# A change to a kernel

A Trainium2 kernel in Tile for eight cores. Each change is traced through the code before it is run; then its result is given, and at the end why.

## The inputs

From the reference program:

~~~python
kernel_name = 'mk_seq_preln_d1_jaxref_r4_123956'
~~~

The reference program's inputs, by name, type and shape, before any split over the cores:

~~~text
L0_attn_hidden_states: bfloat16 [2, 2048, 256]
L0_attn_Wq: bfloat16 [256, 256]
L0_attn_bq: bfloat16 [256]
L0_attn_Wqa: bfloat16 [256, 16]
L0_attn_bqa: bfloat16 [16]
L0_attn_Wk: bfloat16 [256, 256]
L0_attn_bk: bfloat16 [256]
L0_attn_Wka: bfloat16 [256, 16]
L0_attn_bka: bfloat16 [16]
L0_attn_Wt: bfloat16 [256, 256]
L0_attn_bt: bfloat16 [256]
L0_ffn_norm_weight: bfloat16 [256]
L0_ffn_router_w: bfloat16 [8, 256]
L0_ffn_sw1: bfloat16 [256, 1024]
L0_ffn_sb1: bfloat16 [1024]
L0_ffn_sw2: bfloat16 [1024, 256]
L0_ffn_sb2: bfloat16 [256]
L0_ffn_ew1: bfloat16 [8, 256, 1024]
L0_ffn_eb1: bfloat16 [8, 1024]
L0_ffn_ew2: bfloat16 [8, 1024, 256]
L0_ffn_eb2: bfloat16 [8, 256]
~~~

## The kernel

This version passes the check below.

~~~python
from contextlib import ExitStack
from concourse import mybir
from concourse.replica_groups import get_cc_xor_peer_info
import concourse.bass as bass
bf = mybir.dt.bfloat16
f32 = mybir.dt.float32
i16 = mybir.dt.int16
i32 = mybir.dt.int32
u32 = mybir.dt.uint32
ALU = mybir.AluOpType
ACT = mybir.ActivationFunctionType
AX = mybir.AxisListType
ENG = mybir.EngineType
def input_shard_spec():
    return {"L0_attn_hidden_states": ("core_a", ("core_b", "hbm"), None)}
def kernel(tc, ins, outs):
    nc = tc.nc
    out = outs[0]
    G = [list(range(8))]
    V, S, P, T = nc.vector, nc.scalar, nc.gpsimd, nc.tensor
    pid = V.partition_id()
    b4 = V.snap((pid // 4) * 4, min_val=0, max_val=4)
    b4s = S.snap((S.partition_id() // 4) * 4, min_val=0, max_val=4)
    x_in = ins["L0_attn_hidden_states"]
    def after(late, early):
        tc.add_manual_dep(late.ins, early.ins.name,
                          mybir.DependencyInfo(mybir.DependencyClass.Sync, mybir.DependencyReason.DATA), reason="pace")
    with ExitStack() as es:
        cp = es.enter_context(tc.sbuf_pool(name="const", bufs=1))
        wp = es.enter_context(tc.sbuf_pool(name="wts", bufs=1))
        sp = es.enter_context(tc.sbuf_pool(name="work", bufs=1))
        pacc = es.enter_context(tc.psum_pool(name="pacc", bufs=1))
        pmm = es.enter_context(tc.psum_pool(name="pmm", bufs=1))
        psm = es.enter_context(tc.psum_pool(name="psm", bufs=1))
        es.enter_context(tc.manual_schedule(engines={ENG.PE, ENG.SP, ENG.DVE, ENG.Activation, ENG.Pool}))
        turn = {"mm": 0, "sm": 0, "g": 0, "xga": 0}
        def ring(pool, shape, dt, name, n):
            turn[name] += 1
            return pool.tile(shape, dt, name=name, tag=f"{name}{turn[name] % n}")
        def mm(shape, dt=f32):
            return ring(pmm, shape, dt, "mm", 4)
        def sm(shape, dt=f32):
            return ring(psm, shape, dt, "sm", 2)
        def wt(name, shape):
            return wp.tile(shape, bf, name=name)
        bj = cp.tile([128, 10], f32, name="bj")
        V.memset(bj[:], 0.0)
        V.tensor_copy(bj[:, 8:9], bj[:, bass.ds(b4, 1)])
        kd = "(k p) n -> p k n"
        xb = sp.tile([128, 4, 256], bf, name="xb")
        xsrc = x_in[0].rearrange("(p a) d -> p a d", a=4)
        Wq, Wk, Wt_ = wt("Wq", [128, 2, 256]), wt("Wk", [128, 2, 256]), wt("Wt", [128, 2, 256])
        Wqa, Wka = wt("Wqa", [128, 2, 16]), wt("Wka", [128, 2, 16])
        nc.sync.dma_start(out=xb[:, 0:2], in_=xsrc[:, 0:2])
        nc.scalar.dma_start(out=Wq[:], in_=ins["L0_attn_Wq"][:, :].rearrange(kd, p=128))
        nc.sync.dma_start(out=xb[:, 2:4], in_=xsrc[:, 2:4])
        nc.scalar.dma_start(out=Wqa[:], in_=ins["L0_attn_Wqa"][:, :].rearrange(kd, p=128))
        nc.sync.dma_start(out=Wk[:], in_=ins["L0_attn_Wk"][:, :].rearrange(kd, p=128))
        vecs = wt("vecs", [128, 4, 2])
        nc.sync.dma_start(out=Wka[:], in_=ins["L0_attn_Wka"][:, :].rearrange(kd, p=128))
        for i, n in enumerate(("L0_attn_bq", "L0_attn_bk", "L0_ffn_norm_weight", "L0_attn_bt")):
            nc.sync.dma_start(out=vecs[:, i], in_=ins[n][:].rearrange("(k p) -> p k", p=128))
        nc.sync.dma_start(out=Wt_[:], in_=ins["L0_attn_Wt"][:, :].rearrange(kd, p=128))
        rw, rows = wt("rw", [8, 256]), wt("rows", [128, 2, 256])
        P.memset(rows[:], 0.0)
        nc.sync.dma_start(out=rw[:], in_=ins["L0_ffn_router_w"][:, :])
        for i, n in enumerate(("L0_attn_bq", "L0_attn_bt")):
            nc.sync.dma_start(out=rows[i:i + 1, 0], in_=ins[n][:].unsqueeze(0))
        nc.sync.dma_start(out=rows[0:1, 1], in_=ins["L0_ffn_sb2"][:].unsqueeze(0))
        sb1, eb1, eb2 = wt("sb1", [128, 8]), wt("eb1", [128, 8, 8]), wt("eb2", [8, 256])
        sw1, sw2 = wt("sw1", [128, 2, 1024]), wt("sw2", [128, 8, 256])
        w2r = "(p m) n -> p m n"
        early = wp.tile([128, 4, 2048], bf, name="ew_early", tag="ew_early")
        ew1 = [early[:, 2 * e].rearrange("p (k n) -> p k n", k=2) for e in range(2)]
        ew2 = [early[:, 2 * e + 1].rearrange("p (m n) -> p m n", m=8) for e in range(2)]
        ew1 += [wt(f"ew1_{e}", [128, 2, 1024])[:] for e in range(2, 8)]
        ew2 += [wt(f"ew2_{e}", [128, 8, 256])[:] for e in range(2, 8)]
        def load_big(t, src, gate):
            after(nc.sync.dma_start(out=t, in_=src), gate)
        def load_expert(e, which, gate):
            if which == 1:
                load_big(ew1[e], ins["L0_ffn_ew1"][e].rearrange(kd, p=128), gate)
            else:
                load_big(ew2[e], ins["L0_ffn_ew2"][e].rearrange(w2r, m=8), gate)
        onesb = cp.tile([128, 128], bf, name="onesb")
        P.memset(onesb[:], 1.0)
        identb = cp.tile([128, 128], bf, name="identb")
        P.affine_select(out=identb[:], in_=onesb[:], compare_op=ALU.is_equal, fill=0.0, base=0,
                        pattern=[[-1, 128]], channel_multiplier=1)
        cneg = cp.tile([128, 256], bf, name="cneg")
        P.memset(cneg[:], -1.0 / 256.0)
        Cm = cp.tile([128, 2, 256], bf, name="Cm")
        P.affine_select(out=Cm[:], in_=cneg[:].unsqueeze(1).to_broadcast([128, 2, 256]), compare_op=ALU.not_equal,
                        fill=255.0 / 256.0, base=0, pattern=[[128, 2], [-1, 256]], channel_multiplier=1)
        expo = cp.tile([128, 4], f32, name="expo")
        P.memset(expo[:], -0.5)
        mone = cp.tile([128, 4], f32, name="mone")
        P.memset(mone[:], -1.0)
        onesf = cp.tile([128, 128], f32, name="onesf")
        P.memset(onesf[:], 1.0)
        warm = cp.tile([128, 1], f32, name="warm")
        S.activation(warm[:], onesb[:, 0:1], ACT.Exp)
        S.copy(bj[:, 9:10], bj[:, bass.ds(b4s, 1)])
        st = sp.tile([128, 4, 6], f32, name="st")
        mv = sp.tile([128, 4, 2], f32, name="mv")
        rs1 = sp.tile([128, 4], f32, name="rs1")
        xT = sp.tile([128, 2, 512], bf, name="xT")
        def tr_w(W):
            pt = mm([128, 2, 256], bf)
            for ki in range(2):
                for ko in range(2):
                    T.transpose(pt[:, ko, ki * 128:(ki + 1) * 128], W[:, ki, ko * 128:(ko + 1) * 128], identb[:])
            return pt
        def center(W, transposed):
            pt = mm([128, 2, 256])
            for j in range(2):
                for k in range(2):
                    if transposed:
                        T.matmul(pt[:, j], lhsT=W[:, k, j * 128:(j + 1) * 128], rhs=Cm[:, k], start=(k == 0), stop=(k == 1))
                    else:
                        T.matmul(pt[:, j], lhsT=Cm[:, k, j * 128:(j + 1) * 128], rhs=W[:, k], start=(k == 0), stop=(k == 1))
            return pt
        def wtile(name):
            return wp.tile([128, 2, 256], bf, name=name)
        def proj(Wc, a, pt):
            for k in range(2):
                T.matmul(pt[:], lhsT=xT[:, k, a * 128:(a + 1) * 128], rhs=Wc[:, k], start=(k == 0), stop=(k == 1))
        def stats(a):
            V.bn_stats(out=st[:, a], in_=xb[:, a])
            V.bn_aggr(out=mv[:, a], in_=st[:, a])
        def xT_half(h):
            pt = mm([128, 2, 256], bf)
            for a in range(2):
                for k in range(2):
                    T.transpose(pt[:, k, a * 128:(a + 1) * 128], xb[:, 2 * h + a, k * 128:(k + 1) * 128], identb[:])
            return pt
        def warm_pe(n):
            pt = mm([128, 128])
            for _ in range(n):
                T.matmul(pt[:], lhsT=onesb[:], rhs=onesb[:], start=True, stop=True)
        warm_pe(17)
        p0 = xT_half(0)
        S.copy(xT[:, :, 0:256], p0[:])
        pWqT = center(Wq, True)
        WqTc = wtile("WqTc")
        S.copy(WqTc[:], pWqT[:])
        p1 = xT_half(1)
        ve1 = sp.tile([128, 4], f32, name="ve1")
        def bn(a):
            V.bn_stats(out=st[:, a], in_=xb[:, a])
        def ag(a):
            V.bn_aggr(out=mv[:, a], in_=st[:, a])
        bn(0)
        bn(1)
        ag(0)
        bn(2)
        ag(1)
        bn(3)
        ag(2)
        ag(3)
        V.tensor_scalar(out=ve1[:], in0=mv[:, :, 1], scalar1=1e-5, scalar2=None, op0=ALU.add)
        P.tensor_tensor(out=rs1[:], in0=ve1[:], in1=expo[:], op=ALU.pow)
        V.tensor_copy(xT[:, :, 256:512], p1[:])
        hm0 = cp.tile([128, 2, 16], f32, name="hm0")
        hm = cp.tile([128, 2, 16], f32, name="hm")
        P.affine_select(out=hm0[:], in_=onesf[:, :32].rearrange("p (k h) -> p k h", k=2), compare_op=ALU.is_ge, fill=0.0, base=0,
                        pattern=[[128, 2], [-16, 16]], channel_multiplier=1)
        P.affine_select(out=hm[:], in_=hm0[:], compare_op=ALU.is_ge, fill=0.0, base=15,
                        pattern=[[-128, 2], [16, 16]], channel_multiplier=-1)
        warm_pe(3)
        pf = sm([128, 2, 16])
        for ki in range(2):
            for ko in range(2):
                T.matmul(pf[:, ki], lhsT=WqTc[:, ko, ki * 128:(ki + 1) * 128], rhs=Wqa[:, ko], start=(ko == 0), stop=(ko == 1))
        Wqq = sp.tile([128, 2, 16], bf, name="Wqq")
        V.tensor_scalar(out=Wqq[:], in0=pf[:], scalar1=0.25, scalar2=None, op0=ALU.mult)
        pWqc = center(Wq, False)
        Wqc = wtile("Wqc")
        S.copy(Wqc[:], pWqc[:])
        triu = cp.tile([128, 128], bf, name="triu")
        P.affine_select(out=triu[:], in_=onesb[:], compare_op=ALU.is_gt, fill=0.0, base=0,
                        pattern=[[1, 128]], channel_multiplier=-1)
        iot = cp.tile([128, 256], i16, name="iot")
        P.iota(iot[:], pattern=[[1, 256]], base=0, channel_multiplier=0)
        reset = cp.tile([128, 4, 8], f32, name="reset")
        P.memset(reset[:], 1.0)
        P.memset(reset[:, :, 0:1], 0.0)
        xt = [sp.tile([128, 2, 512], bf, name=f"xt{a}") for a in range(4)]
        for a in range(4):
            P.memset(xt[a][:, :, 256:512], 0.0)
        io8 = cp.tile([128, 8, 8], f32, name="io8")
        P.iota(io8[:], pattern=[[0, 8], [1, 8]], base=0, channel_multiplier=0, allow_small_or_imprecise_dtypes=True)
        def score_mm(LT, W):
            ps = sm([128, 4, 16])
            for a in range(4):
                for k in range(2):
                    T.matmul(ps[:, a], lhsT=LT[:, k, a * 128:(a + 1) * 128], rhs=W[:, k], start=(k == 0), stop=(k == 1))
            return ps
        def b4h(ap):
            return ap.unsqueeze(1).to_broadcast([128, 4, 16])
        def soft_max(ps, tag, fill1, fill2, fill3):
            sc = sp.tile([128, 4, 16], f32, name="sc" + tag)
            V.tensor_tensor(out=sc[:], in0=ps[:], in1=rs1[:].unsqueeze(2).to_broadcast([128, 4, 16]), op=ALU.mult)
            m16 = sp.tile([128, 16], bf, name="m16" + tag)
            V.tensor_reduce(out=m16[:], in_=sc[:].rearrange("p a h -> p h a"), axis=AX.X, op=ALU.max)
            pT = sm([16, 128], bf)
            T.transpose(pT[:], m16[:], identb[:])
            fill1()
            nm = sp.tile([16, 1], bf, name="nm" + tag)
            V.tensor_reduce(out=nm[:], in_=pT[:], axis=AX.X, op=ALU.max, negate=True)
            pa = sm([128, 2, 3, 16])
            T.matmul(pa[:, :, 2], lhsT=nm[:].to_broadcast([16, 128]), rhs=identb[:16, :16].unsqueeze(1).to_broadcast([16, 2, 16]), start=True, stop=True)
            fill2()
            d = sp.tile([128, 4, 16], f32, name="d" + tag)
            V.tensor_tensor(out=d[:], in0=sc[:], in1=b4h(pa[:, 0, 2]), op=ALU.add)
            E = sp.tile([128, 4, 16], bf, name="E" + tag)
            S.activation(E[:], d[:], ACT.Exp)
            fill3()
            return E, pa
        def pool_send(E, pa, tok, tag):
            for j in range(2):
                for a in range(4):
                    T.matmul(pa[:, j, 0], lhsT=tok[:, a, j * 128:(j + 1) * 128], rhs=E[:, a], start=(a == 0), stop=(a == 3))
            for a in range(4):
                T.matmul(pa[:, :, 1], lhsT=onesb[:], rhs=E[:, a].unsqueeze(1).to_broadcast([128, 2, 16]), start=(a == 0), stop=(a == 3))
            t = sp.tile([128, 2, 3, 16], f32, name="t" + tag)
            V.tensor_tensor(out=t[:], in0=pa[:], in1=hm[:].unsqueeze(2).to_broadcast([128, 2, 3, 16]), op=ALU.mult)
            pay = sp.tile([128, 6], f32, name="pay" + tag)
            V.tensor_reduce(out=pay[:], in_=t[:].rearrange("p k j h -> p (k j) h"), axis=AX.X, op=ALU.add)
            al = sp.tile([128, 8, 6], f32, name="al" + tag)
            with tc.collective(replica_groups=G, shared_outs=[al[:]], sems=1) as cc:
                (recv,) = cc.sems
                inc = cc.remote_dma_broadcast_einops(al[:], pay[:], remote_sem=recv, repeat="R p f -> S p R f")
                cc.wait_inc(recv, inc, acquire=[al[:]])
            return al
        def combine(al, tag, scale=None):
            my = al[:, bass.ds(b4, 4), :].rearrange("p r (k j) -> p r k j", k=2)
            my_s = al[:, bass.ds(b4s, 4), :].rearrange("p r (k j) -> p r k j", k=2)
            M = sp.tile([128, 2], f32, name="M" + tag)
            first = V.tensor_reduce(out=M[:], in_=my[:, :, :, 2].rearrange("p r k -> p k r"), axis=AX.X, op=ALU.min)
            F2 = sp.tile([128, 4, 2], f32, name="F2" + tag)
            for k in range(2):
                S.activation(F2[:, :, k], my_s[:, :, k, 2], ACT.Exp, scale=-1.0, bias=M[:, k:k + 1])
            W = sp.tile([128, 4, 2, 2], f32, name="W" + tag)
            V.tensor_tensor(out=W[:], in0=my[:, :, :, 0:2], in1=F2[:].unsqueeze(3).to_broadcast([128, 4, 2, 2]), op=ALU.mult)
            R = sp.tile([128, 2, 2], f32, name="R" + tag)
            V.tensor_reduce(out=R[:], in_=W[:].rearrange("p r k j -> p k j r"), axis=AX.X, op=ALU.add)
            pr = sp.tile([128, 2], f32, name="pr" + tag)
            ri = sp.tile([128, 2], f32, name="ri" + tag)
            V.reciprocal(ri[:], R[:, :, 1])
            num = R[:, :, 0]
            if scale is not None:
                u = sp.tile([128, 2], f32, name="u" + tag)
                V.tensor_tensor(out=u[:], in0=num, in1=scale[:], op=ALU.mult)
                num = u[:]
            pr = sp.tile([128, 2], f32, name="pr" + tag)
            V.tensor_tensor(out=pr[:], in0=num, in1=ri[:], op=ALU.mult)
            return pr, first
        Qt = sp.tile([128, 4, 256], bf, name="Qt")
        Kt = sp.tile([128, 4, 256], bf, name="Kt")
        Wkc = wtile("Wkc")
        def evac_tok(eng, dst, a, pt):
            if eng is S:
                S.activation(dst[:, a], pt[:], ACT.Copy, scale=rs1[:, a:a + 1])
            else:
                V.tensor_scalar(out=dst[:, a], in0=pt[:], scalar1=rs1[:, a:a + 1], scalar2=None, op0=ALU.mult)
        ps = score_mm(xT, Wqq)
        pWkc = center(Wk, False)
        S.copy(Wkc[:], pWkc[:])
        def tok_tile(Wc, dst, a, eng):
            pt = mm([128, 256])
            proj(Wc, a, pt)
            return lambda: evac_tok(eng, dst, a, pt)
        late = []
        def fq1():
            tok_tile(Wqc, Qt, 0, S)()
            tok_tile(Wqc, Qt, 1, S)()
        def fq2():
            late.append(tok_tile(Wqc, Qt, 2, V))
            late.append(tok_tile(Wqc, Qt, 3, S))
        def fq3():
            for f in late:
                f()
        Eq, paq = soft_max(ps, "q", fq1, fq2, fq3)
        alq = pool_send(Eq, paq, Qt, "q")
        vecf = cp.tile([128, 4, 2], f32, name="vecf")
        V.tensor_copy(vecf[:], vecs[:])
        bqb = sp.tile([128, 2, 128], bf, name="bqb")
        btb = sp.tile([128, 2, 128], bf, name="btb")
        for k in range(2):
            P.tensor_scalar(out=bqb[:, k], in0=onesb[:], scalar1=vecf[:, 0, k:k + 1], scalar2=None, op0=ALU.mult)
            P.tensor_scalar(out=btb[:, k], in0=onesb[:], scalar1=vecf[:, 3, k:k + 1], scalar2=None, op0=ALU.mult)
        Wka25 = sp.tile([128, 2, 16], f32, name="Wka25")
        V.tensor_scalar(out=Wka25[:], in0=Wka[:], scalar1=0.25, scalar2=None, op0=ALU.mult)
        Wkab = sp.tile([128, 2, 16], f32, name="Wkab")
        V.tensor_tensor(out=Wkab[:], in0=Wka25[:], in1=vecf[:, 0].unsqueeze(2).to_broadcast([128, 2, 16]), op=ALU.mult)
        kT = sp.tile([128, 2, 512], bf, name="kT")
        for j in range(2):
            pt = mm([128, 512])
            for k in range(2):
                T.matmul(pt[:], lhsT=Wkc[:, k, j * 128:(j + 1) * 128], rhs=xT[:, k], start=(k == 0), stop=(k == 1))
            S.copy(kT[:, j], pt[:])
        pr1, g1 = combine(alq, "q")
        after(nc.sync.dma_start(out=sb1[:], in_=ins["L0_ffn_sb1"][:].rearrange("(p m) -> p m", m=8)), g1)
        after(nc.sync.dma_start(out=eb2[:], in_=ins["L0_ffn_eb2"][:, :]), g1)
        load_big(sw1[:], ins["L0_ffn_sw1"][:, :].rearrange(kd, p=128), g1)
        load_big(sw2[:], ins["L0_ffn_sw2"][:, :].rearrange(w2r, m=8), g1)
        Wa = sp.tile([128, 2, 16], bf, name="Wa")
        for k in range(2):
            V.scalar_tensor_tensor(out=Wa[:, k], in0=Wka25[:, k], scalar=pr1[:, k:k + 1], in1=Wkab[:, k], op0=ALU.mult, op1=ALU.add)
        for a in range(4):
            tok_tile(Wkc, Kt, a, S)()
        qT = sp.tile([128, 2, 512], bf, name="qT")
        def q_transposed(k):
            pt = mm([128, 512], bf)
            for a in range(4):
                T.transpose(pt[:, a * 128:(a + 1) * 128], Qt[:, a, k * 128:(k + 1) * 128], identb[:])
            S.activation(qT[:, k], pt[:], ACT.Identity, bias=vecf[:, 0, k:k + 1])
        q_transposed(0)
        warm_pe(6)
        ps = score_mm(kT, Wa)
        pq = sp.tile([128, 2], f32, name="pq")
        V.tensor_tensor(out=pq[:], in0=pr1[:], in1=vecf[:, 0], op=ALU.add)
        bkq = sp.tile([128, 2], f32, name="bkq")
        x1p = [pacc.tile([128, 2, 256], f32, name=f"x1p{h}") for h in range(2)]
        def x1(a):
            return x1p[a % 2][:, a // 2]
        def acc_mm(a, lhsT, rhs, start=False, stop=False):
            T.matmul(x1(a), lhsT=lhsT, rhs=rhs, start=start, stop=stop, skip_group_check=True)
        q_transposed(1)
        warm_pe(4)
        def fk1():
            for a in (0, 1):
                acc_mm(a, identb[:], xb[:, a], start=(a < 2))
            warm_pe(2)
        def fk2():
            for a in (2, 3):
                acc_mm(a, identb[:], xb[:, a], start=(a < 2))
            acc_mm(0, identb[:], Qt[:, 0])
        def fk3():
            V.tensor_tensor(out=bkq[:], in0=pq[:], in1=vecf[:, 1], op=ALU.mult)
        Ek, pak = soft_max(ps, "k", fk1, fk2, fk3)
        alk = pool_send(Ek, pak, Kt, "k")
        sb1f = cp.tile([128, 8], f32, name="sb1f")
        P.tensor_copy(sb1f[:], sb1[:])
        eoS = []
        for i in range(2):
            t = sp.tile([128, 2, 512], bf, name=f"eoS{i}")
            P.memset(t[:], 0.0)
            eoS.append(t)
        WqT, WtT = wtile("WqT"), wtile("WtT")
        p = tr_w(Wt_)
        S.copy(WtT[:], p[:])
        prw = sm([128, 2, 8], bf)
        for k in range(2):
            T.transpose(prw[:, k], rw[:, k * 128:(k + 1) * 128], identb[:8, :8])
        Rf = sp.tile([128, 2, 8], f32, name="Rf")
        V.tensor_tensor(out=Rf[:], in0=prw[:], in1=vecf[:, 2].unsqueeze(2).to_broadcast([128, 2, 8]), op=ALU.mult)
        def split(dst, src):
            V.tensor_copy(dst[:, :, 0:8], src)
            V.tensor_tensor(out=dst[:, :, 8:16], in0=src, in1=dst[:, :, 0:8], op=ALU.subtract)
        RH = sp.tile([128, 2, 16], bf, name="RH")
        split(RH, Rf[:])
        for a in range(4):
            if a:
                acc_mm(a, identb[:], Qt[:, a])
            acc_mm(a, onesb[:], rows[:, 0])
        p = tr_w(Wq)
        def hl_mm(dst, l0, l1, W):
            for i, (k, o) in enumerate(((0, 0), (1, 0), (0, 8), (1, 8))):
                T.matmul(dst, lhsT=(l0, l1)[k], rhs=W[:, k, o:o + 8], start=(i == 0), stop=(i == 3))
        pwr = sm([128, 2, 8])
        for j in range(2):
            hl_mm(pwr[:, j], WtT[:, 0, j * 128:(j + 1) * 128], WtT[:, 1, j * 128:(j + 1) * 128], RH)
        def s48(name):
            return sp.tile([128, 4, 8], f32, name=name)
        def s4(name):
            return sp.tile([128, 4], f32, name=name)
        def bc(ap):
            return ap.unsqueeze(2).to_broadcast([128, 4, 8])
        def be(ap):
            return ap.unsqueeze(1).to_broadcast([128, 4, 8])
        pb = sm([128, 6, 8])
        for a in range(4):
            sl = slice(a * 128, (a + 1) * 128)
            hl_mm(pb[:, a], xT[:, 0, sl], xT[:, 1, sl], RH)
        hl_mm(pb[:, 4], onesb[:], onesb[:], RH)
        hl_mm(pb[:, 5], btb[:, 0], btb[:, 1], RH)
        warm_pe(10)
        pr2, g2 = combine(alk, "k", pq)
        S.copy(WqT[:], p[:])
        load_expert(0, 1, g2)
        after(nc.sync.dma_start(out=eb1[:], in_=ins["L0_ffn_eb1"][:, :].rearrange("e (p m) -> p e m", m=8)), g2)
        load_expert(0, 2, g2)
        for e in range(1, 8):
            load_expert(e, 1, g2)
            load_expert(e, 2, g2)
        WtR = sp.tile([128, 2, 8], f32, name="WtR")
        S.copy(WtR[:], pwr[:])
        pk = sp.tile([128, 2], f32, name="pk")
        V.tensor_tensor(out=pk[:], in0=pr2[:], in1=bkq[:], op=ALU.add)
        Wts = sp.tile([128, 2, 256], bf, name="Wts")
        for k in range(2):
            V.tensor_scalar(out=Wts[:, k], in0=Wt_[:, k], scalar1=pk[:, k:k + 1], scalar2=None, op0=ALU.mult)
        RHm = sp.tile([128, 2, 8], f32, name="RHm")
        for k in range(2):
            V.scalar_tensor_tensor(out=RHm[:, k], in0=WtR[:, k], scalar=pk[:, k:k + 1], in1=Rf[:, k], op0=ALU.mult, op1=ALU.add)
        RM = sp.tile([128, 2, 16], bf, name="RM")
        for a in (0, 2, 1, 3):
            for k in range(2):
                acc_mm(a, qT[:, k, a * 128:(a + 1) * 128], Wts[:, k], stop=(k == 1))
        warm_pe(11)
        st2 = sp.tile([128, 4, 6], f32, name="st2")
        mv2 = [sp.tile([128, 2, 2], f32, name=f"mv2{h}") for h in range(2)]
        ve2 = [sp.tile([128, 2], f32, name=f"ve2{h}") for h in range(2)]
        fr2 = [sp.tile([128, 2], f32, name=f"fr2{h}") for h in range(2)]
        nb2 = [sp.tile([128, 1], f32, name=f"nb2{h}") for h in range(2)]
        fr, mean = s4("fr"), s4("mean")
        hh = [sp.tile([128, 256], bf, name=f"hh{a}") for a in range(4)]
        nT = [sp.tile([128, 512], bf, name=f"nT{k}") for k in range(2)]
        def bn2(a):
            V.bn_stats(out=st2[:, a], in_=x1(a))
        def ag2(a):
            V.bn_aggr(out=mv2[a // 2][:, a % 2], in_=st2[:, a])
        def var_done(h):
            V.tensor_scalar(out=ve2[h][:], in0=mv2[h][:, :, 1], scalar1=1.0 + 1e-8, scalar2=1e-13, op0=ALU.mult, op1=ALU.add)
            P.tensor_tensor(out=fr2[h][:], in0=ve2[h][:], in1=expo[:, 0:2], op=ALU.pow)
        def hh_pair(h):
            V.scalar_tensor_tensor(out=nb2[h][:], in0=mv2[h][:, 1, 0:1], scalar=-1.0, in1=fr2[h][:, 1:2], op0=ALU.mult, op1=ALU.mult)
            S.activation(hh[2 * h + 1][:], x1(2 * h + 1), ACT.Identity, scale=fr2[h][:, 1:2], bias=nb2[h][:])
            V.tensor_scalar(out=hh[2 * h][:], in0=x1(2 * h), scalar1=mv2[h][:, 0, 0:1], scalar2=fr2[h][:, 0:1],
                            op0=ALU.subtract, op1=ALU.mult)
        def nT_half(h):
            pts = []
            for k in range(2):
                pt = mm([128, 256], bf)
                for a in range(2):
                    T.transpose(pt[:, a * 128:(a + 1) * 128], hh[2 * h + a][:, k * 128:(k + 1) * 128], identb[:])
                pts.append(pt)
            V.tensor_scalar(out=nT[0][:, h * 256:(h + 1) * 256], in0=pts[0][:], scalar1=vecf[:, 2, 0:1], scalar2=None, op0=ALU.mult)
            S.activation(nT[1][:, h * 256:(h + 1) * 256], pts[1][:], ACT.Copy, scale=vecf[:, 2, 1:2])
        bn2(0)
        bn2(2)
        ag2(0)
        bn2(1)
        V.tensor_copy(RM[:, :, 0:8], RHm[:])
        ag2(1)
        bn2(3)
        var_done(0)
        V.tensor_tensor(out=RM[:, :, 8:16], in0=RHm[:], in1=RM[:, :, 0:8], op=ALU.subtract)
        ag2(2)
        ag2(3)
        var_done(1)
        pg_ = sm([128, 3, 8])
        for j in range(2):
            hl_mm(pg_[:, j], WqT[:, 0, j * 128:(j + 1) * 128], WqT[:, 1, j * 128:(j + 1) * 128], RM)
        hl_mm(pg_[:, 2], bqb[:, 0], bqb[:, 1], RM)
        warm_pe(6)
        GM = sp.tile([128, 2, 16], bf, name="GM")
        csb = sp.tile([128, 2, 8], f32, name="csb")
        base, lm2 = s48("base"), s48("lm2")
        hh_pair(0)
        V.tensor_copy(GM[:, :, 0:8], pg_[:, 0:2])
        V.tensor_copy(csb[:], pb[:, 4:6])
        hh_pair(1)
        A_, B_ = s4("A_"), s4("B_")
        for h in range(2):
            P.tensor_copy(fr[:, 2 * h:2 * h + 2], fr2[h][:])
            P.tensor_copy(mean[:, 2 * h:2 * h + 2], mv2[h][:, :, 0])
        P.tensor_tensor(out=A_[:], in0=fr[:], in1=rs1[:], op=ALU.mult)
        P.tensor_tensor(out=B_[:], in0=A_[:], in1=mv[:, :, 0], op=ALU.mult)
        nT_half(0)
        V.tensor_tensor(out=GM[:, :, 8:16], in0=pg_[:, 0:2], in1=GM[:, :, 0:8], op=ALU.subtract)
        V.tensor_tensor(out=base[:], in0=pb[:, 0:4], in1=be(csb[:, 1]), op=ALU.add)
        nT_half(1)
        V.tensor_tensor(out=base[:], in0=base[:], in1=be(pg_[:, 2]), op=ALU.add)
        V.tensor_tensor(out=lm2[:], in0=be(csb[:, 0]), in1=bc(mean[:]), op=ALU.mult)
        pl = sm([128, 5, 8])
        hl_mm(pl[:, 4], onesb[:], onesb[:], GM)
        for a in range(4):
            sl = slice(a * 128, (a + 1) * 128)
            hl_mm(pl[:, a], xT[:, 0, sl], xT[:, 1, sl], GM)
        for a in range(4):
            acc_mm(a, onesb[:], rows[:, 1])
        lg, lgm, t1 = s48("lg"), s48("lgm"), s48("t1")
        V.tensor_tensor(out=lm2[:], in0=base[:], in1=lm2[:], op=ALU.subtract)
        V.tensor_tensor(out=t1[:], in0=pl[:, 0:4], in1=bc(A_[:]), op=ALU.mult)
        V.tensor_tensor(out=lm2[:], in0=lm2[:], in1=bc(fr[:]), op=ALU.mult)
        V.tensor_tensor(out=lgm[:], in0=be(pl[:, 4]), in1=bc(B_[:]), op=ALU.mult)
        V.tensor_tensor(out=t1[:], in0=t1[:], in1=lm2[:], op=ALU.add)
        V.tensor_tensor(out=lg[:], in0=t1[:], in1=lgm[:], op=ALU.subtract)
        gsh = sp.tile([128, 8, 512], bf, name="gsh")
        def shared1(m, eng):
            ph = mm([128, 512])
            for k in range(2):
                T.matmul(ph[:], lhsT=sw1[:, k, m::8], rhs=nT[k][:], start=(k == 0), stop=(k == 1))
            if eng is S:
                S.activation(gsh[:, m], ph[:], ACT.Relu, bias=sb1f[:, m:m + 1])
            else:
                V.tensor_scalar(out=gsh[:, m], in0=ph[:], scalar1=sb1f[:, m:m + 1], scalar2=0.0, op0=ALU.add, op1=ALU.max)
        def shared2(a):
            for m in range(8):
                acc_mm(a, gsh[:, m, a * 128:(a + 1) * 128], sw2[:, m])
        def shared_half(lo, hi):
            for m in range(lo, hi):
                acc_mm(3, gsh[:, m, 384:512], sw2[:, m])
        ex, pr = s48("ex"), s48("pr")
        S.activation(ex[:], lg[:], ACT.Exp, scale=-1.0)
        shared1(0, S)
        shared1(1, S)
        shared1(2, S)
        shared1(3, S)
        V.tensor_scalar(out=ex[:], in0=ex[:], scalar1=1.0, scalar2=None, op0=ALU.add)
        V.reciprocal(pr[:], ex[:])
        mx8 = s48("mx8")
        ix8 = sp.tile([128, 4, 8], u32, name="ix8")
        for a in range(4):
            V.max(out=mx8[:, a], in_=pr[:, a])
        for a in range(4):
            V.max_index(out=ix8[:, a], in_max=mx8[:, a], in_values=pr[:, a])
        oh = sp.tile([128, 4, 2, 8], f32, name="oh")
        V.tensor_tensor(out=oh[:], in0=io8[:].rearrange("p (a t) e -> p a t e", a=4),
                        in1=ix8[:, :, 0:2].unsqueeze(3).to_broadcast([128, 4, 2, 8]), op=ALU.is_equal)
        mask = sp.tile([128, 4, 8], bf, name="mask")
        V.tensor_tensor(out=mask[:], in0=oh[:, :, 0], in1=oh[:, :, 1], op=ALU.add)
        for m in range(4, 8):
            shared1(m, S)
        pe2 = sm([128, 2, 8], bf)
        for k in range(2):
            T.transpose(pe2[:, k], eb2[:, k * 128:(k + 1) * 128], identb[:8, :8])
        eb2T = sp.tile([128, 2, 8], f32, name="eb2T")
        prk = sm([128, 13, 8])
        T.matmul(prk[:, 0:4], lhsT=triu[:], rhs=mask[:], start=True, stop=True)
        T.matmul(prk[:, 4:8], lhsT=onesb[:], rhs=mask[:], start=True, stop=True)
        for j in range(4):
            T.matmul(prk[:, 9 + j:13], lhsT=onesb[:], rhs=mask[:, 0:4 - j], start=(j == 0), stop=(j == 3), skip_group_check=True)
        for a in range(2):
            shared2(a)
        ci = sp.tile([1, 8], i32, name="ci")
        oi = sp.tile([1, 8, 8], i32, name="oi")
        cnt, inc_, off, rank = s48("cnt"), s48("inc_"), s48("off"), s48("rank")
        gp = [s48(f"gp{i}") for i in range(2)]
        pos = [s4(f"pos{i}") for i in range(2)]
        V.tensor_copy(cnt[:], prk[:, 4:8])
        V.tensor_copy(oi[:, :, 2:8:2], prk[0:1, 9:12].rearrange("p a e -> p e a"))
        V.tensor_tensor_scan(out=inc_[:].rearrange("p a e -> p (a e)"), data0=reset[:].rearrange("p a e -> p (a e)"),
                             data1=cnt[:].rearrange("p a e -> p (a e)"), initial=0.0, op0=ALU.mult, op1=ALU.add)
        V.tensor_scalar(out=ci[:], in0=prk[0:1, 12], scalar1=1.0, scalar2=512.0, op0=ALU.max, op1=ALU.min)
        V.tensor_tensor(out=off[:], in0=inc_[:], in1=cnt[:], op=ALU.subtract)
        V.tensor_copy(oi[:, :, 1:7:2], off[0:1, 1:4].rearrange("p a e -> p e a"))
        V.tensor_tensor(out=rank[:], in0=prk[:, 0:4], in1=off[:], op=ALU.add)
        V.tensor_copy(oi[:, :, 0:1], off[0:1, 0:1].rearrange("p a e -> p e a"))
        for i in range(2):
            V.tensor_tensor(out=gp[i][:], in0=rank[:], in1=oh[:, :, i], op=ALU.mult)
        for i in range(2):
            V.tensor_reduce(out=pos[i][:], in_=gp[i][:], axis=AX.X, op=ALU.add)
        why = "counts are clamped to 1..512; offsets are prefix sums of a tile's 256 picks or an expert's 512"
        def loads(ap, engines, top):
            return nc.values_load_multi_w_load_instructions(ap, engines=engines, min_val=0, max_val=top,
                                                            skip_runtime_bounds_check_because=why)[1]
        sh = {}
        def shapes(nm, eng, n_e):
            sh[nm] = [eng.shape_register(e) for e in range(8)]
            for q in range(2):
                eng.move_shape(sh[nm][4 * q:4 * q + 4], [[(1, n_e[e])] for e in range(4 * q, 4 * q + 4)])
        def dyn(nm, e, ap):
            return ap.shape_from_register(sh[nm][e])
        n_e = loads(ci[0:1, :], [ENG.PE, ENG.Activation], 512)
        shapes("T", T, n_e)
        shapes("S", S, n_e)
        offs = {"V": {}, "P": {}}
        def offsets(nm, e):
            n = 5 if nm == "V" and e < 7 else 7
            offs[nm][e] = loads(oi[0:1, e, 0:n], [ENG.DVE if nm == "V" else ENG.Pool], 384)
        for e in range(2):
            offsets("P", e)
        pick = [[sp.tile([128, 256], bf, name=f"pick{a}{i}") for i in range(2)] for a in range(4)]
        for a in range(4):
            for i in range(2):
                V.tensor_scalar(out=pick[a][i][:], in0=iot[:], scalar1=pos[i][:, a:a + 1], scalar2=None, op0=ALU.is_equal)
        xga, gs, po = {}, {}, {}
        def seg_in(nm, e, a):
            return slice(0, 128) if a == 0 else bass.ds(offs[nm][e][2 * a], 128)
        def seg_tile(nm, e, a):
            return bass.ds(offs[nm][e][max(2 * a - 1, 0)], 128)
        def copy_in(nm, e, a):
            if a == 0:
                xga[e] = ring(sp, [128, 2, 512], bf, "xga", 3)
            (V if nm == "V" else P).tensor_copy(xga[e][:, :, seg_in(nm, e, a)], xt[a][:, :, seg_tile(nm, e, a)])
        for a in range(4):
            for k in range(2):
                pg = mm([128, 256])
                for i in range(2):
                    T.matmul(pg[:], lhsT=hh[a][:, k * 128:(k + 1) * 128], rhs=pick[a][i][:], start=(i == 0), stop=(i == 1))
                if k == 0 or a == 0:
                    S.activation(xt[a][:, k, 0:256], pg[:], ACT.Copy, scale=vecf[:, 2, k:k + 1])
                else:
                    V.tensor_scalar(out=xt[a][:, k, 0:256], in0=pg[:], scalar1=vecf[:, 2, k:k + 1], scalar2=None, op0=ALU.mult)
            copy_in("P", 0, a)
        shared2(2)
        eb1f = cp.tile([128, 8, 8], f32, name="eb1f")
        V.tensor_copy(eb1f[:], eb1[:])
        shapes("V", V, loads(ci[0:1, :], [ENG.DVE], 512))
        V.tensor_copy(eb2T[:], pe2[:])
        for a in range(4):
            copy_in("P", 1, a)
        den = s4("den")
        wgt = []
        Sm = [sp.tile([128, 2, 128], bf, name=f"Sm{a}") for a in range(4)]
        wsl = sp.tile([128, 4, 2], f32, name="wsl")
        def pick_weights():
            P.tensor_tensor(out=den[:], in0=mx8[:, :, 0], in1=mx8[:, :, 1], op=ALU.add)
            P.tensor_scalar(out=den[:], in0=den[:], scalar1=1e-6, scalar2=None, op0=ALU.add)
            P.tensor_tensor(out=den[:], in0=den[:], in1=mone[:], op=ALU.pow)
            for i in range(2):
                w_ = sp.tile([128, 4], bf, name=f"w{i}")
                P.tensor_tensor(out=w_[:], in0=mx8[:, :, i], in1=den[:], op=ALU.mult)
                wgt.append(w_)
        def slot_weights():
            pt = mm([128, 4, 2])
            for a in range(4):
                for j in range(2):
                    for i in range(2):
                        T.matmul(pt[:, a, j:j + 1], lhsT=pick[a][i][:, j * 128:(j + 1) * 128], rhs=wgt[i][:, a:a + 1], start=(i == 0), stop=(i == 1))
            V.tensor_copy(wsl[:], pt[:])
        def sm_block(a):
            pt = mm([128, 2, 128])
            for j in range(2):
                for i in range(2):
                    T.matmul(pt[:, j], lhsT=pick[a][i][:, j * 128:(j + 1) * 128], rhs=identb[:], start=(i == 0), stop=(i == 1))
            for j in range(2):
                S.activation(Sm[a][:, j], pt[:, j], ACT.Copy, scale=wsl[:, a, j:j + 1])
        eoT = [sp.tile([128, 2, 512], bf, name=f"eoT{a}") for a in range(4)]
        def copy_out(nm, e, a):
            (V if nm == "V" else P).tensor_copy(eoT[a][:, :, seg_tile(nm, e, a)], eoS[e % 2][:, :, seg_in(nm, e, a)])
        def up(e, m):
            if m == 0:
                gs[e] = ring(sp, [128, 8, 512], bf, "g", 2)
            ph = mm([128, 512])
            for k in range(2):
                T.matmul(dyn("T", e, ph[:]), lhsT=ew1[e][:, k, m::8], rhs=dyn("T", e, xga[e][:, k]), start=(k == 0), stop=(k == 1))
            if m % 2 == 0:
                S.activation(dyn("S", e, gs[e][:, m]), dyn("S", e, ph[:]), ACT.Relu, bias=eb1f[:, e, m:m + 1])
            else:
                V.tensor_scalar(out=dyn("V", e, gs[e][:, m]), in0=dyn("V", e, ph[:]), scalar1=eb1f[:, e, m:m + 1], scalar2=0.0, op0=ALU.add, op1=ALU.max)
        def down(e, m):
            if m == 0:
                po[e] = [sm([128, 512]) for k in range(2)]
            for k in range(2):
                T.matmul(dyn("T", e, po[e][k][:]), lhsT=ew2[e][:, m, k * 128:(k + 1) * 128], rhs=dyn("T", e, gs[e][:, m]), start=(m == 0), stop=(m == 7))
        def down_out(e):
            S.activation(dyn("S", e, eoS[e % 2][:, 0]), dyn("S", e, po[e][0][:]), ACT.Identity, bias=eb2T[:, 0, e:e + 1])
            V.tensor_scalar(out=dyn("V", e, eoS[e % 2][:, 1]), in0=dyn("V", e, po[e][1][:]), scalar1=eb2T[:, 1, e:e + 1], scalar2=None, op0=ALU.add)
        offsets("V", 2)
        for e in range(8):
            todo = iter(range(8))
            for m in range(8):
                up(e, m)
                if e == 0 and 2 <= m < 6:
                    shared_half(m - 2, m - 1)
                if e:
                    for _ in range((0, 0, 0, 2, 1, 1, 2, 2)[m]):
                        down(e - 1, next(todo))
                if m == 0 and e + 2 < 8:
                    offsets("P", e + 2)
                if m == 4 and 2 <= e <= 5:
                    sm_block(e - 2)
                if m % 2 and e + 2 < 8:
                    copy_in("VVVP"[m // 2], e + 2, m // 2)
                if m == 5 and e + 3 < 8:
                    offsets("V", e + 3)
            if e == 0:
                pick_weights()
            else:
                down_out(e - 1)
                for a in range(4):
                    copy_out("P", e - 1, a)
                if e == 1:
                    slot_weights()
        shared_half(4, 7)
        for m in range(8):
            down(7, m)
        down_out(7)
        for a in range(3):
            copy_out("V", 7, a)
        copy_out("P", 7, 3)
        shared_half(7, 8)
        of = out[:].flatten_outer_dims().rearrange("(r p a) d -> p r a d", r=8, p=128)
        order = (0, 1, 2, 3)
        obs, eo, pts = {}, {}, {}
        def back(a):
            pts[a] = [mm([128, 256], bf) for j in range(2)]
            eo[a] = sp.tile([128, 2, 256], bf, name=f"eo{a}")
            for j in range(2):
                for k in range(2):
                    T.transpose(pts[a][j][:, k * 128:(k + 1) * 128], eoT[a][:, k, j * 128:(j + 1) * 128], identb[:])
            V.tensor_copy(eo[a][:, 0], pts[a][0][:])
            S.copy(eo[a][:, 1], pts[a][1][:])
        def final(a):
            for j in range(2):
                acc_mm(a, Sm[a][:, j], eo[a][:, j], stop=(j == 1))
            obs[a] = sp.tile([128, 256], bf, name=f"ob{a}")
            (V.tensor_copy if a % 2 == 0 else S.copy)(obs[a][:], x1(a))
        back(0)
        back(1)
        for a in order:
            final(a)
            if a < 2:
                back(a + 2)
        ev = wp.tile([128, 4, 7, 256], bf, name="ev", tag="ew_early")
        with tc.collective(replica_groups=G, shared_outs=[ev[:]], sems=4) as cc:
            for arm in tc.SwitchCoreId([ENG.Pool, ENG.SP]):
                r = arm.logical % 8
                node, first = arm.node_id_4, arm.logical % 128 - r
                if r == 0:
                    n = sum(get_cc_xor_peer_info(first + q, q, node_id_4=node).peer_dma_mask.bit_count() for q in range(1, 8))
                    cc.wait_entry_barrier(synchronizes=[ev[:]])
                    for a in order:
                        nc.sync.dma_start(out=of[:, 0, a], in_=obs[a][:])
                    for a in order:
                        cc.wait_inc(cc.sems[a], n, acquire=[ev[:, a]])
                        nc.sync.dma_start(out=of[:, 1:8, a], in_=ev[:, a])
                else:
                    to = get_cc_xor_peer_info(first + r, r, node_id_4=node)
                    for a in order:
                        cc.remote_dma(ev[:, a, r - 1], obs[a][:], remote_sem=cc.sems[a], pid=to.peer_pid,
                                      routing_id=to.peer_routing_id, dma_engine_mask=to.peer_dma_mask)
~~~

## The check

Each version is built for the chip and then run in the instruction-level simulator with its race detector on. The run must end, and the outputs must be finite and agree with the reference within bounds. A version can fail by a data race, a semaphore race, a deadlock, NaN or inf, wrong values, a read of memory that it has not written, or a refusal by the build. The simulator fills memory that was never written with NaN and refuses most reads of bytes that still belong to an earlier tile. Tile gives a tile its slot at its first write; tiles of one tag take their slots in the order in which the code first writes them, while other ready work may be reordered; a deadlock over slots is found when the kernel is built.

## Change 1, to the kernel above

~~~diff
--- before.py
+++ after.py
@@ -61,15 +61,14 @@
         for i, n in enumerate(("L0_attn_bq", "L0_attn_bk", "L0_ffn_norm_weight", "L0_attn_bt")):
             nc.sync.dma_start(out=vecs[:, i], in_=ins[n][:].rearrange("(k p) -> p k", p=128))
         nc.sync.dma_start(out=Wt_[:], in_=ins["L0_attn_Wt"][:, :].rearrange(kd, p=128))
-        rw, rows = wt("rw", [8, 256]), wt("rows", [128, 2, 256])
+        rw, rows = wt("rw", [8, 256]), wt("rows", [128, 256])
         P.memset(rows[:], 0.0)
         nc.sync.dma_start(out=rw[:], in_=ins["L0_ffn_router_w"][:, :])
         for i, n in enumerate(("L0_attn_bq", "L0_attn_bt")):
-            nc.sync.dma_start(out=rows[i:i + 1, 0], in_=ins[n][:].unsqueeze(0))
-        nc.sync.dma_start(out=rows[0:1, 1], in_=ins["L0_ffn_sb2"][:].unsqueeze(0))
-        sb1, eb1, eb2 = wt("sb1", [128, 8]), wt("eb1", [128, 8, 8]), wt("eb2", [8, 256])
+            nc.sync.dma_start(out=rows[i:i + 1, :], in_=ins[n][:].unsqueeze(0))
+        sb1, eb1, eb2, sb2 = wt("sb1", [8, 128]), wt("eb1", [64, 128]), wt("eb2", [8, 256]), wt("sb2", [128, 256])
         sw1, sw2 = wt("sw1", [128, 2, 1024]), wt("sw2", [128, 8, 256])
-        w2r = "(p m) n -> p m n"
+        w2r = "(m p) n -> p m n"
         early = wp.tile([128, 4, 2048], bf, name="ew_early", tag="ew_early")
         ew1 = [early[:, 2 * e].rearrange("p (k n) -> p k n", k=2) for e in range(2)]
         ew2 = [early[:, 2 * e + 1].rearrange("p (m n) -> p m n", m=8) for e in range(2)]
@@ -301,7 +300,7 @@
                 T.matmul(pt[:], lhsT=Wkc[:, k, j * 128:(j + 1) * 128], rhs=xT[:, k], start=(k == 0), stop=(k == 1))
             S.copy(kT[:, j], pt[:])
         pr1, g1 = combine(alq, "q")
-        after(nc.sync.dma_start(out=sb1[:], in_=ins["L0_ffn_sb1"][:].rearrange("(p m) -> p m", m=8)), g1)
+        after(nc.sync.dma_start(out=sb1[:], in_=ins["L0_ffn_sb1"][:].rearrange("(m p) -> m p", m=8)), g1)
         after(nc.sync.dma_start(out=eb2[:], in_=ins["L0_ffn_eb2"][:, :]), g1)
         load_big(sw1[:], ins["L0_ffn_sw1"][:, :].rearrange(kd, p=128), g1)
         load_big(sw2[:], ins["L0_ffn_sw2"][:, :].rearrange(w2r, m=8), g1)
@@ -342,7 +341,6 @@
         Ek, pak = soft_max(ps, "k", fk1, fk2, fk3)
         alk = pool_send(Ek, pak, Kt, "k")
         sb1f = cp.tile([128, 8], f32, name="sb1f")
-        P.tensor_copy(sb1f[:], sb1[:])
         eoS = []
         for i in range(2):
             t = sp.tile([128, 2, 512], bf, name=f"eoS{i}")
@@ -351,20 +349,22 @@
         WqT, WtT = wtile("WqT"), wtile("WtT")
         p = tr_w(Wt_)
         S.copy(WtT[:], p[:])
-        prw = sm([128, 2, 8], bf)
+        prw = sm([128, 3, 8], bf)
         for k in range(2):
             T.transpose(prw[:, k], rw[:, k * 128:(k + 1) * 128], identb[:8, :8])
+        T.transpose(prw[:, 2], sb1[:], identb[:8, :8])
         Rf = sp.tile([128, 2, 8], f32, name="Rf")
-        V.tensor_tensor(out=Rf[:], in0=prw[:], in1=vecf[:, 2].unsqueeze(2).to_broadcast([128, 2, 8]), op=ALU.mult)
+        V.tensor_tensor(out=Rf[:], in0=prw[:, 0:2], in1=vecf[:, 2].unsqueeze(2).to_broadcast([128, 2, 8]), op=ALU.mult)
         def split(dst, src):
             V.tensor_copy(dst[:, :, 0:8], src)
             V.tensor_tensor(out=dst[:, :, 8:16], in0=src, in1=dst[:, :, 0:8], op=ALU.subtract)
         RH = sp.tile([128, 2, 16], bf, name="RH")
         split(RH, Rf[:])
+        S.copy(sb1f[:], prw[:, 2])
         for a in range(4):
             if a:
                 acc_mm(a, identb[:], Qt[:, a])
-            acc_mm(a, onesb[:], rows[:, 0])
+            acc_mm(a, onesb[:], rows[:])
         p = tr_w(Wq)
         def hl_mm(dst, l0, l1, W):
             for i, (k, o) in enumerate(((0, 0), (1, 0), (0, 8), (1, 8))):
@@ -390,7 +390,8 @@
         pr2, g2 = combine(alk, "k", pq)
         S.copy(WqT[:], p[:])
         load_expert(0, 1, g2)
-        after(nc.sync.dma_start(out=eb1[:], in_=ins["L0_ffn_eb1"][:, :].rearrange("e (p m) -> p e m", m=8)), g2)
+        after(nc.sync.dma_start(out=eb1[:], in_=ins["L0_ffn_eb1"][:, :].rearrange("e (m p) -> (e m) p", m=8)), g2)
+        after(nc.sync.dma_start(out=sb2[:], in_=ins["L0_ffn_sb2"][:].unsqueeze(0).to_broadcast([128, 256])), g2)
         load_expert(0, 2, g2)
         for e in range(1, 8):
             load_expert(e, 1, g2)
@@ -445,9 +446,9 @@
         bn2(1)
         V.tensor_copy(RM[:, :, 0:8], RHm[:])
         ag2(1)
+        V.tensor_tensor(out=RM[:, :, 8:16], in0=RHm[:], in1=RM[:, :, 0:8], op=ALU.subtract)
+        var_done(0)
         bn2(3)
-        var_done(0)
-        V.tensor_tensor(out=RM[:, :, 8:16], in0=RHm[:], in1=RM[:, :, 0:8], op=ALU.subtract)
         ag2(2)
         ag2(3)
         var_done(1)
@@ -480,8 +481,6 @@
         for a in range(4):
             sl = slice(a * 128, (a + 1) * 128)
             hl_mm(pl[:, a], xT[:, 0, sl], xT[:, 1, sl], GM)
-        for a in range(4):
-            acc_mm(a, onesb[:], rows[:, 1])
         lg, lgm, t1 = s48("lg"), s48("lgm"), s48("t1")
         V.tensor_tensor(out=lm2[:], in0=base[:], in1=lm2[:], op=ALU.subtract)
         V.tensor_tensor(out=t1[:], in0=pl[:, 0:4], in1=bc(A_[:]), op=ALU.mult)
@@ -493,17 +492,16 @@
         def shared1(m, eng):
             ph = mm([128, 512])
             for k in range(2):
-                T.matmul(ph[:], lhsT=sw1[:, k, m::8], rhs=nT[k][:], start=(k == 0), stop=(k == 1))
+                T.matmul(ph[:], lhsT=sw1[:, k, m * 128:(m + 1) * 128], rhs=nT[k][:], start=(k == 0), stop=(k == 1))
             if eng is S:
                 S.activation(gsh[:, m], ph[:], ACT.Relu, bias=sb1f[:, m:m + 1])
             else:
                 V.tensor_scalar(out=gsh[:, m], in0=ph[:], scalar1=sb1f[:, m:m + 1], scalar2=0.0, op0=ALU.add, op1=ALU.max)
         def shared2(a):
             for m in range(8):
-                acc_mm(a, gsh[:, m, a * 128:(a + 1) * 128], sw2[:, m])
-        def shared_half(lo, hi):
-            for m in range(lo, hi):
-                acc_mm(3, gsh[:, m, 384:512], sw2[:, m])
+                shared_mm(a, m)
+        def shared_mm(a, m):
+            acc_mm(a, gsh[:, m, a * 128:(a + 1) * 128], sw2[:, m])
         ex, pr = s48("ex"), s48("pr")
         S.activation(ex[:], lg[:], ACT.Exp, scale=-1.0)
         shared1(0, S)
@@ -523,19 +521,21 @@
                         in1=ix8[:, :, 0:2].unsqueeze(3).to_broadcast([128, 4, 2, 8]), op=ALU.is_equal)
         mask = sp.tile([128, 4, 8], bf, name="mask")
         V.tensor_tensor(out=mask[:], in0=oh[:, :, 0], in1=oh[:, :, 1], op=ALU.add)
-        for m in range(4, 8):
+        for m in range(4, 6):
             shared1(m, S)
-        pe2 = sm([128, 2, 8], bf)
-        for k in range(2):
-            T.transpose(pe2[:, k], eb2[:, k * 128:(k + 1) * 128], identb[:8, :8])
         eb2T = sp.tile([128, 2, 8], f32, name="eb2T")
         prk = sm([128, 13, 8])
         T.matmul(prk[:, 0:4], lhsT=triu[:], rhs=mask[:], start=True, stop=True)
         T.matmul(prk[:, 4:8], lhsT=onesb[:], rhs=mask[:], start=True, stop=True)
         for j in range(4):
             T.matmul(prk[:, 9 + j:13], lhsT=onesb[:], rhs=mask[:, 0:4 - j], start=(j == 0), stop=(j == 3), skip_group_check=True)
-        for a in range(2):
-            shared2(a)
+        for m in range(6, 8):
+            shared1(m, S)
+        pe2 = sm([128, 10, 8], bf)
+        for k in range(2):
+            T.transpose(pe2[:, k], eb2[:, k * 128:(k + 1) * 128], identb[:8, :8])
+        T.transpose(pe2[:, 2:10], eb1[:], identb[:64, :64])
+        shared2(0)
         ci = sp.tile([1, 8], i32, name="ci")
         oi = sp.tile([1, 8, 8], i32, name="oi")
         cnt, inc_, off, rank = s48("cnt"), s48("inc_"), s48("off"), s48("rank")
@@ -568,10 +568,11 @@
         n_e = loads(ci[0:1, :], [ENG.PE, ENG.Activation], 512)
         shapes("T", T, n_e)
         shapes("S", S, n_e)
-        offs = {"V": {}, "P": {}}
+        offs = {"V": {}, "P": {}, "S": {}}
+        eng_of = {"V": ENG.DVE, "P": ENG.Pool, "S": ENG.Activation}
         def offsets(nm, e):
             n = 5 if nm == "V" and e < 7 else 7
-            offs[nm][e] = loads(oi[0:1, e, 0:n], [ENG.DVE if nm == "V" else ENG.Pool], 384)
+            offs[nm][e] = loads(oi[0:1, e, 0:n], [eng_of[nm]], 384)
         for e in range(2):
             offsets("P", e)
         pick = [[sp.tile([128, 256], bf, name=f"pick{a}{i}") for i in range(2)] for a in range(4)]
@@ -597,11 +598,11 @@
                 else:
                     V.tensor_scalar(out=xt[a][:, k, 0:256], in0=pg[:], scalar1=vecf[:, 2, k:k + 1], scalar2=None, op0=ALU.mult)
             copy_in("P", 0, a)
-        shared2(2)
+        shared2(1)
         eb1f = cp.tile([128, 8, 8], f32, name="eb1f")
-        V.tensor_copy(eb1f[:], eb1[:])
+        V.tensor_copy(eb1f[:], pe2[:, 2:10])
         shapes("V", V, loads(ci[0:1, :], [ENG.DVE], 512))
-        V.tensor_copy(eb2T[:], pe2[:])
+        V.tensor_copy(eb2T[:], pe2[:, 0:2])
         for a in range(4):
             copy_in("P", 1, a)
         den = s4("den")
@@ -638,7 +639,7 @@
                 gs[e] = ring(sp, [128, 8, 512], bf, "g", 2)
             ph = mm([128, 512])
             for k in range(2):
-                T.matmul(dyn("T", e, ph[:]), lhsT=ew1[e][:, k, m::8], rhs=dyn("T", e, xga[e][:, k]), start=(k == 0), stop=(k == 1))
+                T.matmul(dyn("T", e, ph[:]), lhsT=ew1[e][:, k, m * 128:(m + 1) * 128], rhs=dyn("T", e, xga[e][:, k]), start=(k == 0), stop=(k == 1))
             if m % 2 == 0:
                 S.activation(dyn("S", e, gs[e][:, m]), dyn("S", e, ph[:]), ACT.Relu, bias=eb1f[:, e, m:m + 1])
             else:
@@ -656,8 +657,9 @@
             todo = iter(range(8))
             for m in range(8):
                 up(e, m)
-                if e == 0 and 2 <= m < 6:
-                    shared_half(m - 2, m - 1)
+                if e == 0 and m:
+                    for q in range(m - 1, 8 if m == 7 else m):
+                        shared_mm(2, q)
                 if e:
                     for _ in range((0, 0, 0, 2, 1, 1, 2, 2)[m]):
                         down(e - 1, next(todo))
@@ -669,6 +671,8 @@
                     copy_in("VVVP"[m // 2], e + 2, m // 2)
                 if m == 5 and e + 3 < 8:
                     offsets("V", e + 3)
+                if m == 5 and e == 6:
+                    offsets("S", 7)
             if e == 0:
                 pick_weights()
             else:
@@ -677,17 +681,18 @@
                     copy_out("P", e - 1, a)
                 if e == 1:
                     slot_weights()
-        shared_half(4, 7)
+        for m in range(4):
+            shared_mm(3, m)
         for m in range(8):
             down(7, m)
-        down_out(7)
-        for a in range(3):
-            copy_out("V", 7, a)
-        copy_out("P", 7, 3)
-        shared_half(7, 8)
+        for m in range(4, 8):
+            shared_mm(3, m)
         of = out[:].flatten_outer_dims().rearrange("(r p a) d -> p r a d", r=8, p=128)
         order = (0, 1, 2, 3)
         obs, eo, pts = {}, {}, {}
+        def last_out(a):
+            S.activation(eoT[a][:, 0, seg_tile("S", 7, a)], po[7][0][:, seg_in("S", 7, a)], ACT.Identity, bias=eb2T[:, 0, 7:8])
+            V.tensor_scalar(out=eoT[a][:, 1, seg_tile("V", 7, a)], in0=po[7][1][:, seg_in("V", 7, a)], scalar1=eb2T[:, 1, 7:8], scalar2=None, op0=ALU.add)
         def back(a):
             pts[a] = [mm([128, 256], bf) for j in range(2)]
             eo[a] = sp.tile([128, 2, 256], bf, name=f"eo{a}")
@@ -700,8 +705,12 @@
             for j in range(2):
                 acc_mm(a, Sm[a][:, j], eo[a][:, j], stop=(j == 1))
             obs[a] = sp.tile([128, 256], bf, name=f"ob{a}")
-            (V.tensor_copy if a % 2 == 0 else S.copy)(obs[a][:], x1(a))
+            V.tensor_tensor(out=obs[a][:], in0=x1(a), in1=sb2[:], op=ALU.add)
+        last_out(0)
+        last_out(1)
         back(0)
+        last_out(2)
+        last_out(3)
         back(1)
         for a in order:
             final(a)
~~~

### Trace

1. The diff, in order:
   - `rows` shrinks to [128,256]. `sb1` becomes [8,128], `eb1` [64,128], and `sb2` [128,256] is new. `w2r` becomes "(m p)".
   - The `sb1` DMA lands m on partitions. `P.tensor_copy(sb1f...)` goes. `prw` grows to three blocks, with `S.copy(sb1f[:], prw[:, 2])`.
   - The `eb1` DMA is relaid, and an `sb2` broadcast DMA is added behind `g2`.
   - DVE order changes around `bn2(3)`, and the `rows[:, 1]` accumulation goes.
   - `sw1` and `ew1` slices change from `m::8` to `m*128`.
   - `pe2` moves after `prk` and grows to ten blocks. `shared2` work is redistributed.
   - `offs` gains "S", loaded for expert 7.
   - `down_out(7)` and its `copy_out`s go. `last_out` reads `po[7]` at dynamic offsets.
   - `final` adds `sb2` on DVE.

2. Hidden index layout. Does the new order of the hidden dimension agree everywhere? Hidden unit h is now m*128+p. `sw1[:, k, m*128:(m+1)*128]` puts unit m*128+p on output partition p. `sw2` under "(m p) n -> p m n" puts row m*128+p at [p,m], and `sb1` row m, column p transposes to `sb1f[p,m]`. For m=0, 3 and 7 the units are 0..127, 384..511 and 896..1023 on all three. Expert weights use the same `w2r` and slice. `eb1` row e*8+m transposes to column e*8+m, which `pe2[:, 2:10]` shapes as [8,8], hence `eb1f[p,e,m]`. The layouts match.

3. Small transposes. `sb1` [8,128] with `identb[:8,:8]` gives [128,8], and `eb1` [64,128] with `identb[:64,:64]` gives [128,64]. Both outputs are bf16, unit step and of even length. `prw[:, 2]` starts at 2*8*2=32 bytes, `pe2[:, 2:10]` at the same byte. The Trainium skill's PSUM page says a 2-byte transpose writes pairs in aligned words, and these are aligned. The transposes overwrite and clear bits in the bank, but nothing in those banks accumulates meanwhile. `pe2` spans 160 bytes per partition, well within a bank.

4. Ring "sm". Can the swap of `prk` and `pe2` block? The tiles run `prw`, `pwr`, `pb`, `pg_`, `pl`, `prk`, `pe2`, alternating two tags. `pb` takes `prw`'s slot after the `Rf` multiply and `S.copy(sb1f...)`; both are issued before `pb` and depend only on earlier work. `prk` follows `pb` in tag alternation with `pg_` and `pl`: `pb` and `pl` share one slot, `pg_` and `prk` the other, then `pe2` follows `pl`. Readers of `pl` are the `t1` and `lgm` operations, before the router sigmoid. `pe2` is read by `eb1f` and `eb2T`, before `down(0,0)` first writes `po[0]` in trip e=1. No later allocation precedes its own readers, so no cycle appears.

5. DMA gates. `eb1` and `sb2` wait on `g2`, the first reduce of `combine(alk)`, and `sb1` on `g1`. The `prw[:, 2]` transpose on PE needs `sb1`, which needs only `g1`, already issued on DVE. `pe2` needs `eb1`, after `g2`. The waits point backward. `sb2` is a repeated source into distinct destination rows, which the DMA page allows.

6. Accumulation coverage. For tile 0, `shared2(0)` runs m=0..7; tile 1, `shared2(1)`. Tile 2 in trip e=0: m=1 gives q=0, m=4 gives q=3, m=7 gives `range(6, 8)`, so 6 and 7; eight in all. Tile 3: four before `down(7,...)`, four after. The removed `rows[:, 1]` term returns as `sb2` in `final`, on every partition. `rows` keeps bq and bt in rows 0 and 1 over a full memset, summed by ones. Values agree.

7. DVE reorder. `RM[:, :, 8:16]` moves ahead of `var_done(0)`; its inputs `RHm` and `RM[:, :, 0:8]` are already written, and `ag2(0)` and `ag2(1)` precede `var_done(0)`. It closes.

8. Registers of `last_out`. `offsets("V", e + 3)` at e=4 loads expert 7 with n=7, and `offsets("S", 7)` at e=6, m=5 loads 7. For a=3 `seg_tile` uses index 5 and `seg_in` index 6. At most 384+128=512 columns: inside both `eoT` and `po`. The engines are ScalarE and VectorE, both able to read PSUM at an fp32-aligned address.

9. Who wrote the bytes that `last_out` reads? `down` writes `dyn("T", e, po[e][k][:])`, only n_e columns, with `n_e` from `ci`. For 512 tokens with two picks over eight experts, an average n_7 is 128, with about 32 per tile. Then a=0 reads 0..127; a=1, 32..159; a=2, 64..191; a=3, 96..223. Columns 128..223 lie past the written extent. In general a=3 reads up to off_3+128, while n_7=off_3+cnt_3, so the read stays inside only when cnt_3 is all 128 tokens of that tile.

10. Does something else fill that tail for this tile? In the old code the 128-wide reads were from `eoS`, and `P.memset(t[:], 0.0)` had covered all 512 columns, with the same two tiles persisting; `xt` has its upper half cleared likewise. No line clears `po[7]`. It is a fresh `sm([128, 512])` tile in a bank last used by `po[6]`. Columns up to the earlier n_e hold older tiles' sums. Earlier tenants are narrow: `pa` is 96 columns, `prk` 104. Thus columns past the largest n_e assigned to these slots were never written. A matmul's `start` clears bits over the bank, not data, by the PSUM page, so it supplies no zeros.

11. Would the tail matter for values? Expert 7 is the last segment of a tile's 256 picks, so it ends at tile column 256; the surplus lands in `eoT` columns 256 and up, while `back` transposes only columns 0..255. Results would survive if the stale read were tolerated. The check, however, refuses a read of an earlier tile's bytes and fills unwritten ones with NaN, so the read itself is the fault.

12. Banks in `last_out`. ScalarE reads `po[7][0]`, VectorE `po[7][1]`, two tags, hence two banks; they write separate k halves of `eoT`. `final(0)` on DVE and accumulations of tile 2 share `x1p[0]`, one tile, which dependency tracking orders. No conflict.

13. Weighing: layouts, gates, rings and sums close. The 128-wide `po[7]` read past n_7 is not closed by any line and occurs on every schedule unless one tile sends all its tokens to expert 7. The expected first failure is a read of stale or unwritten PSUM in `last_out`; NaN along the way is the second form. What remains uncertain is how far a dynamically shaped write counts as covering its tile.

Verdict before the run: it reads memory that it has not written, or goes out of bounds (chance of passing: 14 in 100).

### Result

The version read memory that it had not written, or went out of bounds.

~~~text
concourse.bass_interp.WorkerFailure: Worker process crashed during simulation: 1 (exit code 1), 2 (exit code 1), 3 (exit code 1), 4 (exit code 1), 5 (exit code 1), 6 (exit code 1), 7 (exit code 1), 8 (exit code 1)
Worker 1 raised RuntimeError: Attempt to read data for psum tensor sm_1710 (id: 147) accessed memory that's potentially conflicting with
- sm_1666 (line 39, id: 141)
(The other workers' errors are in this exception's `raised`, and on stderr.)
~~~

## Trying a fix

Steps 9 and 10 found this. sm_1710 (id 147) is a `po[7]` tile; sm_1666 (id 141) is its `po[6]` tenant: between them come one `po` tile and four `mm` tiles. The repair must write all 512 columns before `down(7, 0)`, keeping the direct evacuation.

~~~diff
--- before.py
+++ after.py
@@ -648,4 +648,7 @@
             if m == 0:
                 po[e] = [sm([128, 512]) for k in range(2)]
+                if e == 7:
+                    for k in range(2):
+                        V.memset(po[e][k][:], 0.0)
             for k in range(2):
                 T.matmul(dyn("T", e, po[e][k][:]), lhsT=ew2[e][:, m, k * 128:(k + 1) * 128], rhs=dyn("T", e, gs[e][:, m]), start=(m == 0), stop=(m == 7))
~~~

The fp32 memsets become the first writes of both `po[7]` tiles, after `down_out(6)`, so every 128-column read finds zeros or sums of its own tile. The first matmul overwrites its n_e columns after the memset; the zero tail lands past column 255. No space is added and the VectorE order points backward. The remaining risk is a fault in the new `sb2` addition or in the final values that the crash hid. Chance of passing: 88 in 100.

The patched version passed the check.

The run confirms that written tails of `po[7]` clear the refusal, and no second fault appeared; it was not a run on a chip. The patch cures the read of unwritten bytes and keeps the direct evacuation. The first matmuls of `down(7, 0)` now wait for two VectorE memsets.

## Why change 1 failed

The deciding rule, from the check and the message, is that bytes belong to an earlier tile until the new one writes them. Before the change, `down_out` read only n_7 columns of `po[7]`, and `copy_out` took its 128 columns from `eoS`, which `P.memset(t[:], 0.0)` had filled.

By the code only the checker objects: the surplus goes to `eoT` columns from 256 up, which `back` does not transpose, so the memsets change no output.

The trace in hindsight. The forecast was right, and step 9 decided it by setting the 128-wide read against the n_7 columns that `down` writes; step 10 added that no line fills the tail.

Step 13 is false in "unless one tile sends all its tokens to expert 7": it must be tile 3. If another tile does so and cnt_3 is below 128, off_3+128 still exceeds n_7.

The runs settle step 13's open doubt: a dynamically shaped write covers only its own columns, and the rest still counts as the earlier tile's where one wrote it. The patched version leaves the 128-wide reads as they were and passes once a full-width write precedes the matmuls.

To carry over. When a change makes a fixed-width read take data straight from a tile that runtime-sized writes fill, compare the read's end with the written count, and look for the full-width memset that the bypassed staging buffer had.
